# A change to a kernel

A Trainium2 kernel in Tile. Each change is traced through the code before it is run; then its result is given, and at the end why.

## The kernel

This version passes the check below. Parts that the changes do not touch are left out, as marked.

~~~python
import math
from collections import deque
from contextlib import ExitStack
import concourse.bass as bass
import concourse.tile as tile
from concourse import mybir
from concourse.masks import make_identity
F32 = mybir.dt.float32
F32R = mybir.dt.float32r
I32 = mybir.dt.int32
AF = mybir.ActivationFunctionType
ALU = mybir.AluOpType
AX = mybir.AxisListType
PSUM = bass.MemoryType.PSUM
P = 128
B, S, E = 4, 1024, 128
NT = B * S // P
TPB = S // P
EPS = 1e-5
class Block:
    def __init__(self, ctx: ExitStack, tc: tile.TileContext, ins, out):
        self.tc, self.nc, self.ins, self.out = tc, tc.nc, ins, out
        nc = self.nc
# ... lines 24 to 38 stand in the diff
        self.nc.sync.dma_start(t, src.partition_broadcast(P))
        return t
    def load(self, src, name):
        t = self.ctile(list(src.shape), name)
        self.nc.sync.dma_start(t, src)
        return t
    def load_later_weights(self):
        nc, ins = self.nc, self.ins
        self.ffn0_w, self.ffn0_s = {}, {}
        for name in ("w1", "w2", "h1", "h2", "w3"):
            w = ins[f"L0_ffn_{name}_w"]
            self.ffn0_w[name] = t = self.ctile([P, w.shape[0] // P, w.shape[1]], f"{name}_nat")
            nc.sync.dma_start(t, w.rearrange("(c p) i -> p c i", p=P))
            with nc.allow_non_contiguous_dma(reason="at most 512 words"):
                self.ffn0_s[name] = self.load(
                    ins[f"L0_ffn_{name}_s"].rearrange("(c p) -> p c", p=P), f"{name}_s"
# ... lines 55 to 59 left out
        self.first_x = [
            [self.ctile([P, 512], f"first{blk}_{h}", F32R) for h in ("hi", "lo")]
            for blk in range(2)
        ]
        self.half_s, self.both_s = self.ctile([P, 4], "half_s"), self.ctile([P, 4], "both_s")
        nc.vector.tensor_scalar(self.half_s, self.ffn0_s["w1"], 0.5, None, ALU.mult)
        nc.vector.tensor_tensor(self.both_s, self.half_s, self.ffn0_s["w2"], ALU.mult)
# ... lines 67 to 69 left out
        self.gla_w = {
            name: self.load(ins[f"L1_attn_{name}"], f"g{name}")
# ... lines 72 to 74 left out
        wo = ins["L1_attn_Wo"].rearrange("(h j) e -> j h e", h=heads)
        self.gla_w["Wo_nat"] = self.load(ins["L1_attn_Wo"], "gWo_nat")
        self.gla_w["Wo"] = t = self.ctile([P, E], "gWo")
        for j in range(wo.shape[0]):
            nc.sync.dma_start(t[j * heads : (j + 1) * heads, :], wo[j])
        self.gla_w["bgk2"] = self.load(ins["L1_attn_bgk2"].unsqueeze(1), "gbgk2")
        self.gla_w["g_norm_w"] = self.row_bcast(ins["L1_attn_g_norm_w"], "gg_norm_w")
        self.mild = self.ctile([1, 1], "mild", I32)
        self.moe_w = {
            "W1": self.load(ins["L1_ffn_W1"], "mW1"),
            "b1": self.load(ins["L1_ffn_b1"].unsqueeze(1), "mb1"),
            "W2": self.load(ins["L1_ffn_W2"], "mW2"),
            "b2": self.row_bcast(ins["L1_ffn_b2"], "mb2"),
        }
    def compare_pieces(self, work):
        nc = self.nc
        def piece(src):
            r = work.tile([P, 512], F32R, name="rounded", tag="hi")
            eq = work.tile([P, 512], F32, name="eq", tag="raw")
            nc.gpsimd.tensor_copy(r, src)
            nc.gpsimd.tensor_tensor(eq, src, r.bitcast(F32), ALU.subtract)
            nc.gpsimd.tensor_scalar(eq, eq, 0.0, None, ALU.is_equal)
            nc.gpsimd.tensor_tensor(self.same, self.same, eq, ALU.mult)
        out = []
        for nat in self.ffn0_w.values():
            flat = nat.rearrange("p c i -> p (c i)")
            for c in range(0, flat.shape[1], 512):
                out.append(lambda c=c, flat=flat: piece(flat[:, c : c + 512]))
        return out
    def turn_pieces(self, bank):
        nc = self.nc
        def piece(k, nat, dst, ic):
            ps = bank()
            oc_n = nat.shape[1]
            for oc in range(oc_n):
                nc.tensor.transpose(
                    ps[:, oc * P : (oc + 1) * P], nat[:, oc, ic * P : (ic + 1) * P], self.ident
                )
            copy = nc.scalar.copy if k % 2 else nc.vector.tensor_copy
            copy(dst[:, ic, :], ps[:, : oc_n * P])
        out = []
        for name, nat in self.ffn0_w.items():
            for ic in range(nat.shape[2] // P):
                out.append(
# ... lines 119 to 142 stand in the diff
        nc.tensor.matmul(ps[0:1, :], self.mhalf[:, 0:1], self.same, start=True, stop=True)
        top = work.tile([1, 1], F32, name="top", tag="top")
        nc.vector.tensor_reduce(top, ps[0:1, :], AX.X, ALU.max)
        nc.vector.tensor_scalar(self.flag, top, -0.5 * P, None, ALU.is_equal)
    def norm_stats(self, pool, src, n):
        nc = self.nc
        st = pool.tile([P, n, 6], F32, name="ln_st", tag=f"ln_st{n}")
        mv = pool.tile([P, n, 2], F32, name="ln_mv", tag=f"ln_mv{n}")
        rs = pool.tile([P, n], F32, name="ln_rs", tag=f"ln_rs{n}")
        for i in range(n):
            nc.vector.bn_stats(st[:, i, :], src[:, i, :])
        for i in range(n):
            nc.vector.bn_aggr(mv[:, i, :], st[:, i, :])
# ... lines 156 to 161 stand in the diff
        )
    def attention(self):
        tc, nc, ins, xs, ident = self.tc, self.nc, self.ins, self.xs, self.ident
        NC, D, T = 16, 8, 64
        NSET = 2
        NT2 = 4
        KH = 512
        scale = 1.0 / math.sqrt(D)
        with ExitStack() as ctx:
            cp = ctx.enter_context(tc.tile_pool(name="a_const", bufs=1))
            batchp = ctx.enter_context(tc.tile_pool(name="a_batch", bufs=2))
            work = ctx.enter_context(tc.tile_pool(name="a_work", bufs=2))
            expp = ctx.enter_context(tc.tile_pool(name="a_exp", bufs=5))
            ps_big = ctx.enter_context(tc.tile_pool(name="a_psb", bufs=3, space=PSUM))
            ps_acc = ctx.enter_context(tc.tile_pool(name="a_psa", bufs=1, space=PSUM))
# ... lines 177 to 195 stand in the diff
                nc.vector.tensor_reduce(
                    take[key],
                    ident.rearrange("p (g h m) -> p g h m", h=2, m=m)[:, :, 1, :],
                    AX.XY,
                    ALU.add,
                )
                nc.vector.tensor_scalar(sign[key], take[key], -2.0, 1.0, ALU.mult, ALU.add)
            ones = ct([P, P], "a_ones", F32R)
            nc.vector.tensor_scalar(ones, ident, 0.0, 1.0, ALU.mult, ALU.add)
            wv = ct([P, 8, 2, D], "wv")
            nc.sync.dma_start(
                wv, ins["L0_attn_wv"].rearrange("i (h l d) -> i h l d", l=2, d=D)
            )
            wo = ct([P, E], "wo")
            nc.sync.dma_start(wo, ins["L0_attn_wo"])
# ... lines 211 to 222 stand in the diff
            for t in vaug:
                nc.gpsimd.memset(t, 1.0)
            for t in mxpad:
                nc.gpsimd.memset(t, 0.0)
            def misc():
                return ps_misc.tile([P, 512], F32, name="misc", tag="misc")
            def prepare(hf):
                bt = {}
                for key in ("q", "k"):
                    bt[key] = batchp.tile([P, NSET, NC, T], F32R, name=f"{key}{hf}", tag=key)
                bt["v"] = vaug[hf % 2]
                bt["xnb"] = batchp.tile([P, NT2, E], F32, name=f"xnb{hf}", tag="xnb")
                xn = batchp.tile([P, NT2, E], F32, name=f"xn{hf}", tag="xn", bufs=1)
# ... lines 236 to 246 stand in the diff
                def turn():
                    ps = misc()
# ... lines 249 to 260 stand in the diff
                                wpad[key][:, c0 + cc, :],
                                xj[:, j],
# ... lines 263 to 278 stand in the diff
                        hi.bitcast(F32),
# ... lines 280 to 285 stand in the diff
                    for g in range(8):
                        for cl in range(2):
                            nc.tensor.matmul(
                                ps3[cl * T : (cl + 1) * T, g, :],
                                xnT[:, g * T : (g + 1) * T],
                                wv[:, :, cl, :],
                                start=True,
                                stop=True,
                            )
                    nc.vector.tensor_tensor(
                        bt["v"][:, :, :, 0:D],
                        ps3.rearrange("p g (c d) -> p g c d", d=D),
# ... lines 298 to 308 stand in the diff
                qf = bt["q"][:, i].rearrange("p c t -> p (c t)")
                kf = bt["k"][:, i].rearrange("p c t -> p (c t)")
                nm = work.tile([P, 2, 8, 4], F32, name="nm", tag="nm")
                def step(n, jp):
                    ch, kh = n // 2, n % 2
                    need = {("wk", c) for c in range(0, NC, 4)} | {("wq", 2 * ch // 4 * 4)}
                    while not need <= bt["done"]:
                        ahead.popleft()[1]()
                    ps = ps_big.tile([P, 2, KH], F32, name="mx", tag="big")
                    for jj in range(2):
                        j = 2 * jp + jj
                        nc.tensor.matmul(
                            ps[:, jj, :],
                            qf[32 * j : 32 * j + 32, ch * P : (ch + 1) * P],
                            kf[32 * j : 32 * j + 32, kh * KH : (kh + 1) * KH],
# ... lines 324 to 326 left out
                    nc.vector.tensor_reduce(
                        nm[:, kh, ch, 2 * jp : 2 * jp + 2], ps, AX.X, ALU.max, negate=True
                    )
                def place(h):
                    mp = mxpad[h]
                    def turn():
                        ps = misc()
                        for c in range(4):
                            nc.tensor.transpose(ps[:, c * P : (c + 1) * P], mp[:, c, :], ident)
                        nc.scalar.copy(mT[:, h * KH : (h + 1) * KH], ps)
                    sl = slice(4 * h, 4 * h + 4)
                    least = work.tile([P, 4, 4], F32, name="least", tag="least")
                    nc.vector.tensor_tensor(least, nm[:, 0, sl, :], nm[:, 1, sl, :], ALU.min)
                    hi = work.tile([P, 4, 4], F32R, name="mhi", tag="mhi")
                    nc.vector.tensor_copy(hi, least)
                    mp4 = mp.rearrange("p c (j r) -> p c j r", r=32)
                    nc.gpsimd.tensor_copy(mp4[:, :, :, 0], hi.bitcast(F32))
                    nc.gpsimd.tensor_tensor(
                        mp4[:, :, :, 1], least, hi.bitcast(F32), ALU.subtract
                    )
                    after.append((1, turn))
                for n in range(16):
                    for jp in (1, 0):
                        step(n, jp)
                        yield
                    if n % 8 == 7:
                        after.append((0, lambda h=n // 8: place(h)))
            def finish(hf, i, qh, oacc, ctok, xnb):
                got = {}
                def evacuate():
                    got["o"] = work.tile([P, KH], F32, name="o", tag="o", bufs=1)
                    nc.scalar.copy(got["o"], oacc)
                def normalize():
                    ps = misc()
                    for c in range(4):
# ... lines 362 to 380 stand in the diff
                        nc.tensor.transpose(ps[:, h * P : (h + 1) * P], ctok[:, h, :], ident)
                    ctxT = work.tile([P, 2 * P], F32, name="ctxT", tag="ctxT")
                    nc.scalar.copy(ctxT, ps[:, : 2 * P])
                    got["cT"] = ctxT
                def output():
                    ps = misc()
                    for h in range(2):
                        nc.tensor.matmul(
                            ps[:, h * E : (h + 1) * E],
                            got["cT"][:, h * P : (h + 1) * P],
# ... lines 391 to 393 left out
                        )
                    y = work.tile([P, 2, E], F32, name="y", tag="y")
                    nc.vector.tensor_tensor(
                        y,
                        ps[:, : 2 * E].rearrange("p (h e) -> p h e", h=2),
# ... lines 399 to 422 stand in the diff
                        pend["oacc"][32 * j : 32 * j + 32, :],
                        pend["v"][:, j, pend["ch"], :],
                        pend["p"][j // 2][:, j % 2, :],
                        start=pend["ch"] == 0,
                        stop=pend["ch"] == 7,
# ... lines 428 to 430 left out
            n_half = NT // NT2
            sets = [(hf, i) for hf in range(n_half) for i in range(NSET)]
            after = deque()
            ahead = deque()
            mTs = {}
            halves = {}
            compare = []
            LEAD = 10
            def all_maxima():
# ... lines 440 to 446 stand in the diff
            manual.__enter__()
            for _ in range(LEAD):
                for jp in range(2):
# ... lines 450 to 464 stand in the diff
                if i == 0 and hf + 1 < n_half:
                    halves[hf + 1], todo = prepare(hf + 1)
                    ahead.extend(todo)
# ... lines 468 to 478 stand in the diff
                for qh in range(2):
                    oacc = ps_acc.tile([P, KH], F32, name="oacc", tag="oacc")
                    for ch in range(8):
                        mT = mTs[s]
                        pt = []
                        for jp in range(2):
                            ps = ps_big.tile([P, 2, KH], F32, name="sc", tag="big")
                            for jj in range(2):
                                rows = slice(32 * (2 * jp + jj), 32 * (2 * jp + jj) + 32)
                                nc.tensor.matmul(
                                    ps[:, jj, :],
                                    kf[rows, ch * P : (ch + 1) * P],
                                    qf[rows, qh * KH : (qh + 1) * KH],
# ... lines 492 to 494 left out
                            for jj in range(2):
                                rows = slice(32 * (2 * jp + jj), 32 * (2 * jp + jj) + 32)
                                nc.tensor.matmul(
                                    ps[:, jj, :],
                                    ones[rows, :],
                                    mT[rows, qh * KH : (qh + 1) * KH],
                                    start=False,
                                    stop=True,
                                )
                            pr = expp.tile([P, 2, KH], F32, name="pr", tag="pr")
                            nc.scalar.activation(pr, ps, AF.Exp, scale=scale)
                            pt.append(pr)
                            next(follow, None)
# ... lines 508 to 515 stand in the diff
                            if ch == 7 else None,
                        )
# ... lines 518 to 526 stand in the diff
        xn = keep
        if xn is None:
            xn = pool.tile([P, n, E], F32, name=f"{tag}n", tag=f"{tag}n")
        out = pool.tile([P, n * P], F32, name=f"{tag}T", tag=f"{tag}T")
        for h in range(0, n, 4):
            ps = ps_pool.tile([P, 512], F32, name=f"{tag}ps", tag="turn")
            for k in range(4):
                self.norm_apply(xn[:, h + k, :], src[:, h + k, :], mv, rs, h + k)
                nc.tensor.transpose(ps[:, k * P : (k + 1) * P], xn[:, h + k, :], self.ident)
            nc.vector.tensor_copy(out[:, h * P : (h + 4) * P], ps)
        return out
    def ffn0(self, behind):
        tc, nc, xs, ident = self.tc, self.nc, self.xs, self.ident
        FC, TB = 4, 512
        w_nat = self.ffn0_w
        with ExitStack() as ctx:
            cp = ctx.enter_context(tc.tile_pool(name="f_const", bufs=1))
            work = ctx.enter_context(tc.tile_pool(name="f_work", bufs=2))
# ... lines 545 to 547 left out
            for name in ("w1", "w2", "h1", "h2", "w3"):
                nat = w_nat[name]
                oc_n, ic_n = nat.shape[1], nat.shape[2] // P
                t = cp.tile([P, ic_n, oc_n * P], F32, name=f"{name}T", tag=f"{name}T")
                for ic in range(ic_n):
                    ps = ps_t.tile([P, 512], F32, name="wps", tag="turn")
                    for oc in range(oc_n):
                        nc.tensor.transpose(
                            ps[:, oc * P : (oc + 1) * P], nat[:, oc, ic * P : (ic + 1) * P], ident
# ... lines 557 to 560 left out
            def linear(name, src, oc):
                ps = ps_m.tile([P, TB], F32, name="mm", tag="mm")
                n = wT[name].shape[1]
                for ic in range(n):
                    nc.tensor.matmul(
                        ps,
                        wT[name][:, ic, oc * P : (oc + 1) * P],
                        src[:, ic, :],
# ... lines 569 to 575 left out
            turned = self.turned_norm(work, ps_t, xs[:, 0:4, :], "f", 4)
            for blk in range(n_blocks):
                xT = turned.unsqueeze(1)
                h = work.tile([P, FC, TB], F32, name="h", tag="h")
                for oc in range(FC):
# ... lines 581 to 583 left out
                    nc.scalar.activation(sg, gate, AF.Silu, scale=col("w1", oc))
                    nc.vector.scalar_tensor_tensor(
                        h[:, oc, :], val, col("w2", oc), sg, ALU.mult, ALU.mult
                    )
                if blk + 1 < n_blocks:
                    n1 = 4 * (blk + 1)
                    turned = self.turned_norm(work, ps_t, xs[:, n1 : n1 + 4, :], "f", 4)
# ... lines 591 to 602 left out
    def ffn0_rounded(self, behind):
        tc, nc, xs, ident = self.tc, self.nc, self.xs, self.ident
# ... lines 605 to 607 left out
        with ExitStack() as ctx:
            work = ctx.enter_context(tc.tile_pool(name="r_work", bufs=2))
# ... lines 610 to 622 left out
            def bank():
                return ps_m.tile([P, TB], F32, name="mm", tag="mm")
            def products(name, out, src, ic, n_ic):
                for h, half in enumerate(src):
                    for oc, ps in out.items():
                        nc.tensor.matmul(
                            ps,
                            wT[name][:, ic, oc * P : (oc + 1) * P],
                            half,
                            start=ic == 0 and h == 0,
                            stop=ic == n_ic - 1 and h == 1,
                        )
            def norm(blk):
                src = xs[:, 4 * blk : 4 * blk + 4, :]
                got = {}
                def stats():
                    got["ln"] = self.norm_stats(work, src, 4)
                def apply():
                    got["xn"] = xn = work.tile([P, 4, E], F32, name="xn", tag="xn", bufs=1)
                    for k in range(4):
                        self.norm_apply(xn[:, k, :], src[:, k, :], *got["ln"], k)
                def turn():
                    x2 = halves("x", 2)
                    ps = ps_t.tile([P, TB], F32, name="tps", tag="turn")
                    for k in range(4):
                        nc.tensor.transpose(ps[:, k * P : (k + 1) * P], got["xn"][:, k, :], ident)
                    nc.scalar.copy(x2[0], ps)
                    nc.vector.tensor_tensor(x2[1], ps, x2[0].bitcast(F32), ALU.subtract)
                    return x2
                return stats, apply, turn
# ... lines 653 to 716 left out
            for blk in range(n_blocks):
                h, h_next, gp = h_next, None, [nothing] * 5
                x2 = []
# ... lines 720 to 748 left out
    def add_turned(self, ps_pool, yT, n0):
        nc = self.nc
        ps = ps_pool.tile([P, 512], F32, name="yps", tag="turn")
        for k in range(4):
            nc.tensor.transpose(ps[:, k * P : (k + 1) * P], yT[:, k * P : (k + 1) * P], self.ident)
        xt = self.xs[:, n0 : n0 + 4, :]
        nc.vector.tensor_tensor(xt, ps.rearrange("p (k e) -> p k e", k=4), xt, ALU.add)
    def gla(self):
        tc, nc, xs, ident = self.tc, self.nc, self.xs, self.ident
        H, HK, HV, GLR, HB = 8, 16, 16, 16, 512
        NH = S // HB
        with ExitStack() as ctx:
            cp = ctx.enter_context(tc.tile_pool(name="g_const", bufs=1))
            batchp = ctx.enter_context(tc.tile_pool(name="g_batch", bufs=2))
            work = ctx.enter_context(tc.tile_pool(name="g_work", bufs=2))
# ... lines 764 to 766 left out
            def ct(shape, name):
                return cp.tile(shape, F32, name=name, tag=name)
            nat = self.gla_w
# ... lines 770 to 800 left out
            def bank(name):
                return ps_t.tile([P, HB], F32, name=name, tag="turn")
            def prepare(b):
                n0 = b * TPB
# ... lines 805 to 832 left out
            for b in range(B):
                xT, qT, kT, dec = cur
                acc = [ps_o.tile([P, HB], F32, name=f"acc{hb}", tag=f"acc{hb}") for hb in range(NH)]
                def gather(a, qhs):
                    for hb in range(NH):
                        for jq in range(4):
                            nc.tensor.matmul(
                                acc[hb][32 * jq : 32 * jq + 32, :],
                                sel[:, a].rearrange("p a h -> p (a h)"),
                                qhs[jq][:, hb * HB : (hb + 1) * HB],
                                start=a == 0,
                                stop=a == 3,
                            )
                pend = None
                for a in range(4):
                    qhs = []
                    for jq in range(4):
# ... lines 850 to 864 left out
                        qh = work.tile([P, S], F32, name="qh", tag="qh", bufs=8)
# ... lines 866 to 884 left out
                for hb in range(NH):
# ... lines 886 to 906 left out
                    n0 = b * TPB + 4 * hb
                    xt = xs[:, n0 : n0 + 4, :]
# ... lines 909 to 921 left out
    def gla_decay(self, blk, pool, ps_pool):
        nc, GLR, HB = self.nc, 16, 512
        nat = self.gla_w
# ... lines 925 to 928 left out
        src = self.xs[:, 4 * blk : 4 * blk + 4, :]
        got = {}
        def stats():
            got["ln"] = self.norm_stats(pool, src, 4)
        def apply():
            got["xn"] = xn = pool.tile([P, 4, E], F32, name="dn", tag="dn")
            for k in range(4):
                self.norm_apply(xn[:, k, :], src[:, k, :], *got["ln"], k)
        def turn():
            ps = ps_pool.tile([P, HB], F32, name="dps", tag="turn")
            for k in range(4):
                nc.tensor.transpose(ps[:, k * P : (k + 1) * P], got["xn"][:, k, :], self.ident)
            nc.scalar.copy(xT, ps)
        def rank():
            ps = ps_pool.tile([P, HB], F32, name="lps", tag="turn")
            nc.tensor.matmul(ps[:GLR], nat["Wgk1"], xT, start=True, stop=True)
            got["lr"] = lr = pool.tile([GLR, HB], F32, name="lr", tag="lr")
            nc.scalar.copy(lr, ps[:GLR])
        def logs():
            ps = ps_pool.tile([P, HB], F32, name="zps", tag="turn")
            nc.tensor.matmul(ps, nat["Wgk2"], got["lr"], start=True, stop=True)
            got["low"] = low = pool.tile([P, HB], F32, name="low", tag="low")
            got["dec"] = dec = pool.tile([P, HB], F32, name="dec", tag="dec")
# ... lines 952 to 969 left out
        ps = ps_pool.tile([P, 512], F32, name="fps", tag="turn")
# ... lines 971 to 980 left out
    def gla_chunked(self, beside):
        tc, nc, xs, ident = self.tc, self.nc, self.xs, self.ident
        H, HK, HV, HB, C = 8, 16, 16, 512, self.C
        NH, PC = S // HB, HB // C
        with ExitStack() as ctx:
            cp = ctx.enter_context(tc.tile_pool(name="c_const", bufs=1))
            batchp = ctx.enter_context(tc.tile_pool(name="c_batch", bufs=2))
            work = ctx.enter_context(tc.tile_pool(name="c_work", bufs=2))
# ... lines 989 to 991 left out
            def ct(shape, name):
                return cp.tile(shape, F32, name=name, tag=name)
            nat = self.gla_w
# ... lines 995 to 1024 left out
            def bank(name):
                return ps_t.tile([P, HB], F32, name=name, tag="turn")
# ... lines 1027 to 1070 left out
            def scores(un, m):
                res = []
                for half in range(2):
                    ps = ps_a.tile([P, 2, 2, 2, C], F32, name="att", tag="att")
                    for cc in range(2):
                        ch = 2 * m + cc
                        for h in range(2):
                            rows = slice(32 * (2 * half + h), 32 * (2 * half + h) + 32)
# ... lines 1079 to 1097 left out
            for u in range(NH * B):
# ... lines 1099 to 1103 left out
                for c in range(PC):
# ... lines 1105 to 1113 left out
                    last = hb == NH - 1 and c == PC - 1
# ... lines 1115 to 1145 left out
                            add = work.tile([P, P], F32, name="add", tag="add")
# ... lines 1147 to 1177 left out
                n0 = b * TPB + 4 * hb
                xt = xs[:, n0 : n0 + 4, :]
# ... lines 1180 to 1183 left out
    def moe(self, within=None):
        tc, nc, ins, xs = self.tc, self.nc, self.ins, self.xs
        Z, K, RH, FF, FC, TB = 8, 3, 32, 512, 4, 512
        with ExitStack() as ctx:
            cp = ctx.enter_context(tc.tile_pool(name="m_const", bufs=1))
            batchp = ctx.enter_context(tc.tile_pool(name="m_batch", bufs=2))
            small = ctx.enter_context(tc.tile_pool(name="m_small", bufs=2))
            def ct(shape, name, dtype=F32):
                return cp.tile(shape, dtype, name=name, tag=name)
# ... lines 1193 to 1209 left out
            def route(b, xT, ps_t):
# ... lines 1211 to 1224 left out
                pr = small.tile([P, Z], F32, name="pr", tag="pr")
# ... lines 1226 to 1262 left out
                for k in range(K):
                    wa = batchp.tile([P, FF], F32, name=f"wa{k}", tag=f"wa{k}")
                    wb = batchp.tile([P, FC * E], F32, name=f"wb{k}", tag=f"wb{k}")
                    for t, src in ((wa, wa_rows), (wb, wb_rows)):
                        nc.gpsimd.indirect_dma_start(
                            out=t,
                            out_offset=None,
                            in_=src,
                            in_offset=bass.IndirectOffsetOnAxis(ap=at_i[:, k : k + 1], axis=0),
                        )
                    nc.vector.tensor_scalar(wb, wb, wt[:, k : k + 1], None, ALU.mult)
                    zones.append((wa.rearrange("d (p c) -> d c p", c=FC), wb))
                return zones
            def prepare(b, ps_t):
                x_b = xs[:, b * TPB : (b + 1) * TPB, :]
                xn = batchp.tile([P, TPB, E], F32, name="xn", tag="xn")
                xT = self.turned_norm(batchp, ps_t, x_b, "m", TPB, keep=xn)
                zones = route(b, xT, ps_t)
                nc.gpsimd.tensor_tensor(x_b, x_b, xn, ALU.add)
                return xT, zones
            dst = self.out.rearrange("b s e -> (b s) e").rearrange("(n p) e -> p n e", p=P)
            got = []
            if within:
                within(lambda banks: got.append(prepare(0, banks)))
            work = ctx.enter_context(tc.tile_pool(name="m_work", bufs=2))
# ... lines 1288 to 1290 left out
            cur = got[0] if got else prepare(0, ps_t)
            for b in range(B):
                xT, zones = cur
                for hb in range(S // TB):
# ... lines 1295 to 1297 left out
                    def down():
                        n, g = pend.pop(0)
                        k, fc = steps[n]
                        nc.tensor.matmul(
                            zT,
                            zones[k][1][:, fc * E : (fc + 1) * E],
# ... lines 1304 to 1307 left out
                    for n, (k, fc) in enumerate(steps):
# ... lines 1309 to 1318 left out
                        pend.append((n, g))
# ... lines 1320 to 1323 left out
                    while pend:
                        down()
                    zS = work.tile([P, TB], F32, name="zS", tag="zS")
                    nc.vector.tensor_copy(zS, zT)
                    n0 = b * TPB + 4 * hb
                    self.add_turned(ps_t, zS, n0)
                    nc.sync.dma_start(dst[:, n0 : n0 + 4, :], xs[:, n0 : n0 + 4, :])
# ... lines 1331 to 1337 stand in the diff
            result = "it is the result of a comparison: 0 or 1"
            rounded = tc.nc.values_load(k.flag, skip_runtime_bounds_check_because=result)
            with tc.If(rounded > 0) as cmp:
                k.with_decays(k.ffn0_rounded)
            with cmp.Else():
                k.with_decays(k.ffn0)
# ... lines 1344 to 1349 left out
_INS = [
    "L0_attn_x", "L0_attn_wq", "L0_attn_bq", "L0_attn_wk", "L0_attn_bk", "L0_attn_wv",
# ... lines 1352 to 1358 left out
def kernel(**inputs):
# ... lines 1360 to 1370 left out
    out = nc.dram_tensor("out_0", (B, S, E), F32, kind="ExternalOutput").ap()
# ... lines 1372 to 1375 left out
~~~

## The check

Each version is built for the chip and then run in the instruction-level simulator with its race detector on. The run must end, and the outputs must be finite and agree with the reference within bounds. A version can fail by a data race, a semaphore race, a deadlock, NaN or inf, wrong values, a read of memory that it has not written, or a refusal by the build. The simulator fills memory that was never written with NaN and refuses most reads of bytes that still belong to an earlier tile. Tile gives a tile its slot at its first write; tiles of one tag take their slots in the order in which the code first writes them, while other ready work may be reordered; a deadlock over slots is found when the kernel is built.

## Change 1, to the kernel above

~~~diff
--- before.py
+++ after.py
@@ -24,15 +24,16 @@
         self.const = ctx.enter_context(tc.tile_pool(name="const", bufs=1))
         self.xs = self.ctile([P, NT, E], "xs")
         self.ident = self.ctile([P, P], "ident")
+        self.load_x(ins["L0_attn_x"], 0, 1)
         make_identity(nc, self.ident)
         self.mhalf = self.ctile([P, 16], "mhalf")
         nc.gpsimd.memset(self.mhalf, -0.5)
     def ctile(self, shape, name, dtype=F32):
         return self.const.tile(shape, dtype, name=name, tag=name)
-    def load_x(self, x):
+    def load_x(self, x, first, last):
         src = x.rearrange("b s e -> (b s) e").rearrange("(n p) e -> p n e", p=P)
         h = TPB // 2
-        for n in range(0, NT, h):
+        for n in range(first * h, last * h, h):
             self.nc.sync.dma_start(self.xs[:, n : n + h, :], src[:, n : n + h, :])
     def row_bcast(self, src, name):
         t = self.ctile([P, src.shape[0]], name)
@@ -119,24 +120,21 @@
                     lambda k=len(out), nat=nat, dst=self.ffn0_r[name], ic=ic: piece(k, nat, dst, ic)
                 )
         return out
-    def first_pieces(self, work, bank):
-        nc, out = self.nc, []
+    def first_pieces(self, work, keep, bank):
+        nc, out, turns = self.nc, [], []
         for blk, x2 in enumerate(self.first_x):
             src = self.xs[:, 4 * blk : 4 * blk + 4, :]
-            got = {}
-            def norm(src=src, got=got):
-                mv, rs = self.norm_stats(work, src, 4)
-                got["xn"] = xn = work.tile([P, 4, E], F32, name="xn", tag="raw")
-                for k in range(4):
-                    self.norm_apply(xn[:, k, :], src[:, k, :], mv, rs, k)
-            def turn(x2=x2, got=got):
+            xn = keep.tile([P, 4, E], F32, name=f"first_xn{blk}", tag=f"first_xn{blk}")
+            stats, gather, apply = self.norm_pieces(work, src, 4, xn)
+            def turn(x2=x2, xn=xn):
                 ps = bank()
                 for k in range(4):
-                    nc.tensor.transpose(ps[:, k * P : (k + 1) * P], got["xn"][:, k, :], self.ident)
+                    nc.tensor.transpose(ps[:, k * P : (k + 1) * P], xn[:, k, :], self.ident)
                 nc.scalar.copy(x2[0], ps)
                 nc.vector.tensor_tensor(x2[1], ps, x2[0].bitcast(F32), ALU.subtract)
-            out += [(0, norm), (1, turn)]
-        return out[0::2] + out[1::2]
+            out += [(0, f, 1) for f in stats] + [(0, gather, 1), (0, apply, 2)]
+            turns.append((1, turn, 1))
+        return out + turns
     def set_flag(self, work, bank):
         nc = self.nc
         ps = bank()
@@ -156,6 +154,26 @@
         nc.vector.tensor_scalar(rs, mv[:, :, 1], EPS, None, ALU.add)
         nc.gpsimd.tensor_tensor(rs, rs, self.mhalf[:, :n], ALU.pow)
         return mv, rs
+    def norm_pieces(self, pool, src, n, dst):
+        nc = self.nc
+        st = pool.tile([P, n, 6], F32, name="lp_st", tag=f"ln_st{n}")
+        mv = pool.tile([P, n, 2], F32, name="lp_mv", tag=f"ln_mv{n}")
+        rs = pool.tile([P, n], F32, name="lp_rs", tag=f"ln_rs{n}")
+        def stats(i):
+            for k in (i, i + 1):
+                nc.vector.bn_stats(st[:, k, :], src[:, k, :])
+        def gather():
+            for i in range(n):
+                nc.vector.bn_aggr(mv[:, i, :], st[:, i, :])
+            nc.vector.tensor_scalar(rs, mv[:, :, 1], EPS, None, ALU.add)
+            nc.gpsimd.tensor_tensor(rs, rs, self.mhalf[:, :n], ALU.pow)
+        def apply():
+            for i in range(n):
+                nc.gpsimd.tensor_scalar(
+                    dst[:, i, :], src[:, i, :], mv[:, i, 0:1], rs[:, i : i + 1],
+                    ALU.subtract, ALU.mult,
+                )
+        return [lambda i=i: stats(i) for i in range(0, n, 2)], gather, apply
     def norm_apply(self, dst, src, mv, rs, i):
         self.nc.vector.tensor_scalar(
             dst, src, mv[:, i, 0:1], rs[:, i : i + 1], ALU.subtract, ALU.mult
@@ -177,19 +195,31 @@
             ps_misc = ctx.enter_context(tc.tile_pool(name="a_psm", bufs=1, space=PSUM))
             def ct(shape, name, dtype=F32):
                 return cp.tile(shape, dtype, name=name, tag=name)
-            wpad = {}
-            for key in ("wq", "wk"):
-                nat = ct([P, NC, D], f"{key}_nat")
+            wpad, b4 = {}, {}
+            nats, rows = {}, {}
+            for key, bkey in (("wk", "bk"), ("wq", "bq")):
+                nats[key] = nat = ct([P, NC, D], f"{key}_nat")
                 nc.sync.dma_start(nat, ins[f"L0_attn_{key}"].rearrange("i (c d) -> i c d", d=D))
+                rows[key] = ct([NC, D], f"{bkey}_row")
+                nc.sync.dma_start(
+                    rows[key], ins[f"L0_attn_{bkey}"].rearrange("(c d) -> c d", d=D)
+                )
+            for key in ("wk", "wq"):
                 wp = ct([P, NC, 4, D], f"{key}_pad")
-                nc.vector.tensor_copy(wp, nat.unsqueeze(2).to_broadcast([P, NC, 4, D]))
+                nc.vector.tensor_copy(wp, nats[key].unsqueeze(2).to_broadcast([P, NC, 4, D]))
                 wpad[key] = wp.rearrange("p c r d -> p c (r d)")
-            b4 = {"wq": ct([P, NC], "bq4"), "wk": ct([P, NC], "bk4")}
-            for key, bkey in (("wq", "bq"), ("wk", "bk")):
-                src = ins[f"L0_attn_{bkey}"].rearrange("(c d) -> d c", d=D)
-                with nc.allow_non_contiguous_dma(reason="128 words"):
-                    for j in range(16):
-                        nc.scalar.dma_start(b4[key][D * j : D * j + D, :], src)
+                wide = ct([NC, 16, D], f"{key}_wide")
+                nc.vector.tensor_copy(wide, rows[key].unsqueeze(1).to_broadcast([NC, 16, D]))
+                ps = ps_misc.tile([P, 512], F32, name="b4ps", tag="misc")
+                nc.tensor.matmul(
+                    ps[:, :NC],
+                    wide.rearrange("c j d -> c (j d)"),
+                    ident[:NC, :NC],
+                    start=True,
+                    stop=True,
+                )
+                b4[key] = ct([P, NC], f"{key}_b4")
+                nc.vector.tensor_copy(b4[key], ps[:, :NC])
             take, sign = {}, {}
             for key, m in (("wq", D), ("wk", 2 * D)):
                 take[key], sign[key] = ct([P, 1], f"{key}_take"), ct([P, 1], f"{key}_sign")
@@ -211,12 +241,13 @@
             bvb = ct([P, 8, D], "bvb")
             bsrc = ins["L0_attn_bv"].rearrange("(h l d) -> l h d", l=2, d=D)
             for cl in range(2):
-                nc.scalar.dma_start(
+                nc.sync.dma_start(
                     bvb[cl * T : (cl + 1) * T], bsrc[cl].partition_broadcast(T)
                 )
             bo_b, gamma_b, beta_b = (
                 self.row_bcast(ins[f"L0_attn_{k}"], f"{k}_b") for k in ("bo", "gamma", "beta")
             )
+            self.load_x(ins["L0_attn_x"], 1, NT // NT2)
             self.load_later_weights()
             vaug = [ct([P, 8, 8, 32], f"vaug{i}") for i in range(2)]
             mxpad = [ct([P, 4, P], f"mxpad{i}") for i in range(2)]
@@ -236,11 +267,9 @@
                 xnT = batchp.tile([P, NT2 * P], F32, name=f"xnT{hf}", tag="xnT", bufs=1)
                 x_h = xs[:, hf * NT2 : (hf + 1) * NT2, :]
                 got = {}
-                def stats():
-                    got["ln"] = self.norm_stats(work, x_h, NT2)
+                stats, gather, on_pool = self.norm_pieces(work, x_h, NT2, xn)
                 def apply():
-                    for n in range(NT2):
-                        self.norm_apply(xn[:, n, :], x_h[:, n, :], *got["ln"], n)
+                    on_pool()
                     nc.gpsimd.tensor_tensor(
                         bt["xnb"], xn, bo_b.unsqueeze(1).to_broadcast([P, NT2, E]), ALU.add
                     )
@@ -249,12 +278,10 @@
                     for n in range(NT2):
                         nc.tensor.transpose(ps[:, n * P : (n + 1) * P], xn[:, n, :], ident)
                     nc.scalar.copy(xnT, ps)
-                def project(key, c0):
-                    bt["done"].add((key, c0))
-                    ps = misc()
-                    ps3 = ps.rearrange("p (c n) -> p c n", c=4)
+                def products(ps, key, c0, cn):
+                    ps3 = ps.rearrange("p (c n) -> p c n", c=cn)
                     xj = xnT.rearrange("p (i j t) -> p j i t", j=4, t=T)
-                    for cc in range(4):
+                    for cc in range(cn):
                         for j in range(4):
                             nc.tensor.matmul(
                                 ps3[32 * j : 32 * j + 32, cc, :],
@@ -263,16 +290,18 @@
                                 start=True,
                                 stop=True,
                             )
+                    bias = b4[key][:, c0 : c0 + cn].unsqueeze(2).unsqueeze(3)
+                    return (
+                        ps3.rearrange("p c (i t) -> p c i t", t=T),
+                        bias.to_broadcast([P, cn, NSET, T]),
+                    )
+                def project(key, c0):
+                    bt["done"].add((key, c0))
+                    ps, bias = products(misc(), key, c0, 4)
                     raw = work.tile([P, 4, NSET, T], F32, name="raw", tag="raw")
-                    nc.vector.tensor_tensor(
-                        raw,
-                        ps3.rearrange("p c (i t) -> p c i t", t=T),
-                        b4[key][:, c0 : c0 + 4].unsqueeze(2).unsqueeze(3)
-                        .to_broadcast([P, 4, NSET, T]),
-                        ALU.add,
-                    )
+                    nc.vector.tensor_tensor(raw, ps, bias, ALU.add)
                     hi = work.tile([P, 4, NSET, T], F32R, name="hi", tag="hi")
-                    nc.vector.tensor_scalar(hi, raw, sign[key], None, ALU.mult)
+                    nc.gpsimd.tensor_scalar(hi, raw, sign[key], None, ALU.mult)
                     nc.gpsimd.tensor_scalar(raw, raw, take[key], None, ALU.mult)
                     nc.gpsimd.tensor_tensor(
                         bt[key[1]][:, :, c0 : c0 + 4, :].rearrange("p i c t -> p c i t"),
@@ -280,6 +309,23 @@
                         raw,
                         ALU.add,
                     )
+                def project8(key, c0):
+                    bt["done"] |= {(key, c0), (key, c0 + 4)}
+                    ps = ps_big.tile([P, 2 * KH], F32, name="pj", tag="big")
+                    ps, bias = products(ps, key, c0, 8)
+                    raw = expp.tile([P, 8, NSET, T], F32, name="raw8", tag="pr")
+                    nc.vector.tensor_tensor(raw, ps, bias, ALU.add)
+                    hi = expp.tile([P, 8, NSET, T], F32R, name="hi8", tag="pr")
+                    nc.scalar.activation(hi, raw, AF.Copy, scale=sign[key])
+                    for i in range(NSET):
+                        nc.vector.scalar_tensor_tensor(
+                            bt[key[1]][:, i, c0 : c0 + 8, :],
+                            raw[:, :, i, :],
+                            take[key],
+                            hi.bitcast(F32)[:, :, i, :],
+                            ALU.mult,
+                            ALU.add,
+                        )
                 def values():
                     ps = misc()
                     ps3 = ps.rearrange("p (g n) -> p g n", g=8)
@@ -298,11 +344,22 @@
                         bvb.unsqueeze(1).to_broadcast([P, 8, 8, D]),
                         ALU.add,
                     )
-                todo = [(0, stats), (0, apply), (1, turn)]
-                for k in ("wk", "wq"):
-                    todo += [(1, lambda k=k, c=c: project(k, c)) for c in range(0, NC, 4)]
-                todo += [(1, values)]
                 bt["done"] = set()
+                todo = [(0, f, 1) for f in stats]
+                if hf == 0:
+                    todo += [(0, gather, 1), (0, on_pool, 1), (1, turn, 1)]
+                    for k in ("wk", "wq"):
+                        todo += [(1, lambda k=k, c=c: project8(k, c), 1) for c in (0, 8)]
+                    todo += [(1, values, 1), (0, lambda: nc.gpsimd.tensor_tensor(
+                        bt["xnb"], xn, bo_b.unsqueeze(1).to_broadcast([P, NT2, E]), ALU.add
+                    ), 1)]
+                else:
+                    todo += [(0, gather, 1), (0, apply, 3), (1, turn, 2)]
+                    for k in ("wk", "wq"):
+                        todo += [
+                            (1, lambda k=k, c=c: project(k, c), 4) for c in range(0, NC, 4)
+                        ]
+                    todo += [(1, values, 1)]
                 return bt, todo
             def maxima(s, bt, i):
                 mTs[s] = mT = work.tile([P, NC * T], F32R, name="mT", tag="mT")
@@ -362,19 +419,20 @@
                         nc.tensor.transpose(
                             ps[:, c * P : (c + 1) * P], got["o"][:, c * P : (c + 1) * P], ident
                         )
-                    ps4 = ps.rearrange("p (c j r) -> p c j r", c=4, r=32)
-                    rc = work.tile([P, 4, 4], F32, name="rc", tag="rc")
+                    got["ps"] = ps4 = ps.rearrange("p (c j r) -> p c j r", c=4, r=32)
+                    got["rc"] = rc = work.tile([P, 4, 4], F32, name="rc", tag="rc")
                     nc.vector.reciprocal(rc, ps4[:, :, :, D])
+                    divide(0)
+                def divide(cl):
                     cv = ctok.rearrange("p h (q c l d) -> p q l c h d", q=2, l=2, d=D)
-                    for cl in range(2):
-                        rows = slice(cl * T, (cl + 1) * T)
-                        for jl in range(2):
-                            nc.vector.tensor_tensor(
-                                cv[jl * T : (jl + 1) * T, qh, cl],
-                                ps4[rows, :, jl::2, 0:D],
-                                rc[rows, :, jl::2].unsqueeze(3).to_broadcast([T, 4, 2, D]),
-                                ALU.mult,
-                            )
+                    rows = slice(cl * T, (cl + 1) * T)
+                    for jl in range(2):
+                        nc.vector.tensor_tensor(
+                            cv[jl * T : (jl + 1) * T, qh, cl],
+                            got["ps"][rows, :, jl::2, 0:D],
+                            got["rc"][rows, :, jl::2].unsqueeze(3).to_broadcast([T, 4, 2, D]),
+                            ALU.mult,
+                        )
                 def project():
                     ps = misc()
                     for h in range(2):
@@ -399,24 +457,26 @@
                         xnb[:, 2 * i : 2 * i + 2, :],
                         ALU.add,
                     )
-                    got["y"] = y
-                    got["ln"] = self.norm_stats(work, y, 2)
-                def residual():
-                    y = got["y"]
                     z = work.tile([P, 2, E], F32, name="z", tag="z")
-                    for h in range(2):
-                        self.norm_apply(z[:, h, :], y[:, h, :], *got["ln"], h)
-                    n0 = hf * NT2 + 2 * i
-                    xt = xs[:, n0 : n0 + 2, :]
-                    def row(t):
-                        return t.unsqueeze(1).to_broadcast([P, 2, E])
-                    nc.gpsimd.tensor_tensor(z, z, row(gamma_b), ALU.mult)
-                    nc.gpsimd.tensor_tensor(z, z, row(beta_b), ALU.add)
-                    nc.gpsimd.tensor_tensor(xt, xt, z, ALU.add)
+                    (stats,), gather, apply = self.norm_pieces(work, y, 2, z)
+                    def statistics():
+                        stats()
+                        gather()
+                    def residual():
+                        apply()
+                        n0 = hf * NT2 + 2 * i
+                        xt = xs[:, n0 : n0 + 2, :]
+                        def row(t):
+                            return t.unsqueeze(1).to_broadcast([P, 2, E])
+                        nc.gpsimd.tensor_tensor(z, z, row(gamma_b), ALU.mult)
+                        nc.gpsimd.tensor_tensor(z, z, row(beta_b), ALU.add)
+                        nc.gpsimd.tensor_tensor(xt, xt, z, ALU.add)
+                    after.extendleft([(0, residual), (0, statistics)])
                 evacuate()
                 after.append((1, normalize))
+                after.append((0, lambda: divide(1)))
                 if qh:
-                    after.extend([(1, project), (1, output), (0, residual)])
+                    after.extend([(1, project), (1, output)])
             def weighted(pend):
                 for j in range(4):
                     nc.tensor.matmul(
@@ -440,7 +500,7 @@
                 for s, (hf, i) in enumerate(sets):
                     yield from maxima(s, halves[hf], i)
             halves[0], todo = prepare(0)
-            for _, f in todo:
+            for _, f, _ in todo:
                 f()
             follow = all_maxima()
             manual = tc.manual_schedule(engines={mybir.EngineType.PE})
@@ -450,15 +510,20 @@
                     next(follow)
                 while after:
                     after.popleft()[1]()
-            def others():
-                free = True
-                for queue in (after, ahead):
-                    if queue and (free or not queue[0][0]):
-                        banks, f = queue.popleft()
-                        f()
-                        free = free and not banks
-                if free and not ahead and compare:
+            step = [0, 0, 0]
+            def others(free):
+                step[0] += 1
+                if after and (free or not after[0][0]):
+                    banks, f = after.popleft()
+                    f()
+                    free = free and not banks
+                if ahead and step[0] >= step[1] and (free or not ahead[0][0]):
+                    _, f, gap = ahead.popleft()
+                    step[1] = step[0] + gap
+                    f()
+                if compare and step[0] >= step[2]:
                     compare.pop(0)()
+                    step[2] = step[0] + 6
             pend = None
             for s, (hf, i) in enumerate(sets):
                 cur = halves[hf]
@@ -468,11 +533,11 @@
                     if hf == 1:
                         compare.extend(self.compare_pieces(work))
                 elif i == 0:
-                    first = self.first_pieces(work, misc)
-                    ahead.extend(first[:2])
-                    ahead.extend((1, f) for f in self.turn_pieces(misc))
-                    ahead.extend(first[2:])
-                    ahead.append((1, lambda: self.set_flag(work, misc)))
+                    first = self.first_pieces(work, batchp, misc)
+                    ahead.extend(first[:-2])
+                    ahead.extend((1, f, 1) for f in self.turn_pieces(misc))
+                    ahead.extend(first[-2:])
+                    ahead.append((1, lambda: self.set_flag(work, misc), 1))
                 qf = cur["q"][:, i].rearrange("p c t -> p (c t)")
                 kf = cur["k"][:, i].rearrange("p c t -> p (c t)")
                 ctok = work.tile([P, 2, E], F32, name="ctok", tag="ctok")
@@ -508,8 +573,7 @@
                             if jp:
                                 if pend:
                                     weighted(pend)
-                            else:
-                                others()
+                            others(jp == 0)
                         pend = dict(
                             oacc=oacc, v=cur["v"][:, 4 * i : 4 * i + 4], ch=ch, p=pt,
                             finish=(lambda a=(hf, i, qh, oacc, ctok, cur["xnb"]): finish(*a))
@@ -518,9 +582,8 @@
             manual.__exit__(None, None, None)
             weighted(pend)
             assert not compare
-            for queue in (ahead, after):
-                while queue:
-                    queue.popleft()[1]()
+            while ahead or after:
+                (ahead or after).popleft()[1]()
     def turned_norm(self, pool, ps_pool, src, tag, n, keep=None):
         nc = self.nc
         mv, rs = self.norm_stats(pool, src, n)
@@ -1331,7 +1394,6 @@
 def tile_block(tc, ins, out):
     with ExitStack() as ctx:
         k = Block(ctx, tc, ins, out)
-        k.load_x(ins["L0_attn_x"])
         k.attention()
         with ExitStack() as decay:
             k.gla_decay_setup(decay.enter_context(tc.tile_pool(name="d_const", bufs=1)))
~~~

### Trace

1. The hunks, in order.
   - Init and `load_x`: tiles 0:4 of `xs` are loaded in `__init__`; the rest after the attention constants.
   - `first_pieces`: 3-tuples, with `first_xn{blk}` in the `keep` pool (`batchp`).
   - `norm_pieces`: split statistics, with the normalisation on GpSimd; tags `ln_st/mv/rs{n}`.
   - Biases: `b4` is built from row tiles by a matmul in the `misc` bank. The `bvb` DMA moves to sync.
   - `prepare`: `products`, `project8` (tag `big`, tag `pr`), gaps in `todo`; `hi` goes to GpSimd.
   - `finish`: `divide(1)` becomes its own piece, and statistics/residual are pushed left.
   - `others(free)`: called at both `jp`, with gap counters; `compare` runs every 6 steps.
   - Drain: `ahead` first, then `after`.

2. Are all of `xs` written before being read? `NT` = 32 and `h` = 4. `load_x(…, 0, 1)` gives n=0; `load_x(…, 1, NT // NT2)` is (1, 8), giving n=4,8,…,28. Together they cover 0..31. The second call precedes `prepare(0)`. Closed.

3. Does `b4` hold the old values? `wide[c, j, d] = row[c, d]`, 16 partitions by 128. The matmul gives out[8j+d, c] = sum over c' of `wide[c', j, d]` · ident[c', c] = b[8c+d], which is what the sixteen DMAs placed. Both operands start at partition 0, K=16, N=16 fp32 in one bank with `start=True`. The copy reads only `ps[:, :NC]`. `ident` is written in `__init__`. The values match.

4. `project8(key, c0)` for c0=0 and 8. The `pj` tile is [P, 1024] fp32, 4 KiB or two banks, the size of `mx`. PSUM stays at 3·2+1+1 = 8 banks. With cn=8, each `ps3` slice is 128 columns; cc=0..3 lie in bank one and 4..7 in bank two, so no matmul crosses a bank. Each is a closed group with disjoint columns, and four quadrants are written per cc. The add reads one PSUM input and writes `raw8` to SBUF, so the single-PSUM-input rule holds.

5. Is the arithmetic the same? `hi8` = rounded(raw·sign) on ScalarE, whose scale may be a per-partition pointer operand as the Trainium skill (ScalarE page) states. Then raw·take + hi: on take=0 rows it is rounded(raw), on take=1 rows raw − rounded(raw). Shapes: out `bt[...][:, i, c0:c0+8, :]` is [P,8,64], and so are both inputs. `raw8` and `hi8` are 4 KiB like `pr`; eight tiles pass through five slots, and each is released by its two STTs before later allocations need it. No cycle.

6. `norm_pieces`: n=4 gives `stats(0)` and `stats(2)`, covering k=0..3; n=2 gives one closure, matching `(stats,)`. The range loops bind i by default. GpSimd reads `mv` and `rs` in SBUF only: `xn`, `first_xn`, `y` and `z` are all SBUF. The power and its readers share GpSimd partitions, with Tile adding the waits. Legal.

7. `all_maxima` pops `ahead.popleft()[1]()`: index 1 remains the function in a 3-tuple. `for _, f, _ in todo` fits too. In `prepare(0)`, `xnb` is filled last, still before any `finish`. `bt["done"]` is assigned before any closure runs.

8. Can the gaps delay `values` or a projection past its reader? Count t from 1 at set (hf,0), odd t being free, 32 steps per set. `follow` leads by 20, so it enters (hf+1,0) at t=45. `place` arrives at t=13, 29, 45 and 61; `finish` at 2, 18, 34 and 50. Pops:
   - t=1, 2 the stats; 3 `gather` beside `normalize`; 4 `apply` (gap 3) beside `divide(1)`.
   - `after` holds the bank turn at 5 and 7 (project, output); 8 statistics; 9 residual and `turn`.
   - 11 wk0; 15 is taken by the mT turn; 17 wk4; 19 `normalize`; 21 wk8; 25 wk12.
   - 29 wq0; 31 mT turn; 33 wq4; 35, 37 and 39 `after`; 41 wq8; 45 wq12; 47 mT turn; 49 `values`.

   The first scores of hf+1 come at t=65 and its first `weighted` at t=68. All nine pieces are traced before that, and even the maxima at 45 find all of wk and wq0 done. Closed with room.

9. `divide(1)` reads `got["ps"]`, the single `misc` slot, one step after `normalize`. Can another `misc()` be written between? In the same call `free` becomes False, so a banked `ahead` piece is skipped. In the next call `after[0]` is `divide(1)`, non-bank, popped before `ahead` is looked at. The only other source is the forced pop inside `follow`, and step 8 shows no unmet need at those places (t=3–4, 19–20, 35–36, 51–52). In the drain the two are adjacent in `after`. So no other `misc()` is written between.

10. Order in `after`: `extendleft([residual, statistics])` puts statistics first. `divide(1)` precedes `project`, so `ctok` is complete before its transposes. `z` is first written in `apply`, before the gamma multiply.

11. `compare` now interleaves with `project` in tags `hi` and `raw`, two slots each. Each piece's chain is complete in trace order, so a slot waits only on earlier work. It starts at hf=0, when `hf + 1`... correction: the print puts `if hf == 1` there, so it starts at set 2. The piece count is not printed, but a piece every 6 steps in 14·32 = 448 steps allows over 70; the weights are at most some tens of 512-column pieces. The assertion holds and `self.same` is complete before `set_flag` in the last half.

12. `first_pieces` list: eight (4 per block) then two turns; `first[:-2]` and `first[-2:]` split exactly. `xs[:, 0:8]` was finalised by halves 0 and 1, far before hf=7. Leftovers drain, `ahead` first, without touching anything `after` produces.

13. SBUF: the growth is `first_xn0/1`, 2 KiB × 2 buffers × 2 = 8 KiB, plus wide and row tiles of about 1.1 KiB before padding. The full total cannot be formed because weight shapes are left out; nothing printed shows the limit crossed.

14. Names: `rows` starts as a dict and is rebound to slices only after the last dict use; `divide` has its own local. `step` in `maxima` is a nested function, while `others` uses the outer list.

15. The forecast is a pass. The riskiest new access is `divide(1)` reading the only `misc` bank in a later piece. The remaining doubt is the unsummed 9 KiB of SBUF.

Verdict before the run: it passes the check (chance of passing: 80 in 100).

### Result

The version passed the check. It also gave the right result on a Trainium2 chip.

## Why change 1 passed

A near version read memory that it had not written, or went out of bounds:

~~~text
RuntimeError: Attempt to read data for sbuf tensor mT_713 (id: 114) accessed memory that's uninitialized
~~~

From that version to this one:

~~~diff
--- before.py
+++ after.py
@@ -358,5 +358,5 @@
                     for k in ("wk", "wq"):
                         todo += [
-                            (1, lambda k=k, c=c: project(k, c), 3) for c in range(0, NC, 4)
+                            (1, lambda k=k, c=c: project(k, c), 4) for c in range(0, NC, 4)
                         ]
                     todo += [(1, values, 1)]
@@ -512,11 +512,10 @@
                     after.popleft()[1]()
             step = [0, 0, 0]
-            def others():
-                free = True
+            def others(free):
                 step[0] += 1
-                if after:
+                if after and (free or not after[0][0]):
                     banks, f = after.popleft()
                     f()
-                    free = not banks
+                    free = free and not banks
                 if ahead and step[0] >= step[1] and (free or not ahead[0][0]):
                     _, f, gap = ahead.popleft()
@@ -525,5 +524,5 @@
                 if compare and step[0] >= step[2]:
                     compare.pop(0)()
-                    step[2] = step[0] + 3
+                    step[2] = step[0] + 6
             pend = None
             for s, (hf, i) in enumerate(sets):
@@ -575,6 +574,5 @@
                                 if pend:
                                     weighted(pend)
-                            else:
-                                others()
+                            others(jp == 0)
                         pend = dict(
                             oacc=oacc, v=cur["v"][:, 4 * i : 4 * i + 4], ch=ch, p=pt,
~~~

The tightest place is the maxima handed to the scores through `mT`. Count steps from 1 in a set: 32 `next(follow, None)` calls per set and a lead of 20. `place(1)` is therefore appended at step 13. The first read of `mT[rows, qh * KH : (qh + 1) * KH]` with `qh` = 1 comes at step 17, and its matmuls are issued before that step's `others`.

In this version, `others(jp == 0)` runs every step. From the second set on, the previous set's `finish` fills `after` at step 2: `normalize` 3, `divide(1)` 4, `project` 5, `output` 7, `statistics` 8, `residual` 9. `place` pops at 13 and its `turn`, which writes `mT`, at 15. That is two steps early.

The near version called `others()` only at `jp` 0 and popped one `after` piece per call. The same six pieces take steps 3, 5, 7, 9, 11 and 13, `place` 15 and `turn` 17, after the step-17 scores. The read of `mT`'s second half then precedes its write in program order, and Tile adds no wait for a write traced later. The message names `mT_713` but no set; by the count it is likely the second. The first set has no earlier `finish`, so its `turn` falls at 15 even there. The deciding rule comes from the code: the write must be traced before the read.

The trace in hindsight. The forecast was right, but its reasons missed the tight place. Step 8 computed the very schedule ("15 is taken by the mT turn") and tested it only against `values` and the projections, not against the step-17 score read of `mT`. Recounted, its pop list holds. Step 15 picked `divide(1)` as the riskiest access, and that access is indeed ordered as step 9 says. Steps 11 and 13 rested on left-out weight shapes ("some tens of 512-column pieces", the SBUF total). The pass settles both: `assert not compare` held and the build found space.

To carry over. When a software queue of deferred pieces is lengthened or its call rate changed, count the pops from each append to the piece that writes a buffer, and compare that step with the first instruction that reads it, in a set that also carries the previous set's leftovers.
